# A change to a kernel

A Trainium2 kernel in raw Bass. Each change is traced through the code before it is run; then its result is given, and at the end why.

## The inputs

The reference program's inputs, by name, type and shape:

~~~text
L0_attn_x: float32 [8, 512, 128]
L0_attn_Wq: float32 [128, 128]
L0_attn_bq: float32 [128]
L0_attn_Wk: float32 [128, 128]
L0_attn_bk: float32 [128]
L0_attn_Wv: float32 [128, 128]
L0_attn_bv: float32 [128]
L0_attn_Wp: float32 [128, 128]
L0_attn_bp: float32 [128]
L0_attn_lambda_q1: float32 [8, 1, 8]
L0_attn_lambda_k1: float32 [8, 1, 8]
L0_attn_lambda_q2: float32 [8, 1, 8]
L0_attn_lambda_k2: float32 [8, 1, 8]
L0_ffn_router_weight: float32 [8, 128]
L0_ffn_ff_pre_act_weight: float32 [8, 512, 128]
L0_ffn_gate_weight: float32 [8, 512, 128]
L0_ffn_ff_post_act_weight: float32 [8, 128, 512]
L1_attn_W_K: float32 [16, 64, 128]
L1_attn_W_Q: float32 [16, 64, 128]
L1_attn_W_V: float32 [16, 64, 128]
L1_attn_W_O: float32 [128, 1024]
L1_ffn_router_w: float32 [128, 8]
L1_ffn_router_bias: float32 []
L1_ffn_gate_w: float32 [8, 128, 64]
L1_ffn_up_w: float32 [8, 128, 64]
L1_ffn_down_w: float32 [8, 64, 128]
L1_ffn_s_gate_w: float32 [128, 256]
L1_ffn_s_up_w: float32 [128, 256]
L1_ffn_s_down_w: float32 [256, 128]
~~~

## The kernel

This version passes the check below. Parts that the changes do not touch are left out, as marked.

~~~python
from collections import Counter
import numpy as np
import concourse.bass as bass
from concourse import mybir
from concourse.alu_op_type import AluOpType as ALU
F32 = mybir.dt.float32
F32R = mybir.dt.float32r
BF16 = mybir.dt.bfloat16
I32 = mybir.dt.int32
U32 = mybir.dt.uint32
ACT = mybir.ActivationFunctionType
AX = mybir.AxisListType
NB = 8
NT = 32
E = 8
# ... lines 16 to 42 left out
UNITS = [(b, r, qb) for b in range(NB) for r in range(8) for qb in (3, 0, 2, 1)]
NU = len(UNITS)
# ... lines 45 to 51 left out
    def wait_ge(self, sem, value):
        if value > self.seen.get(sem.name, 0):
            self.e.wait_ge(sem, value)
            self.seen[sem.name] = value
class Signal:
    def __init__(self, nc, name, marks, step=1):
        self.sem = nc.alloc_semaphore(name)
        self.marks = list(marks)
        self.value = {m: step * (i + 1) for i, m in enumerate(self.marks)}
        self.no = {m: i for i, m in enumerate(self.marks)}
        self.step = step
        self.n = 0
    def inc(self, *mark):
        assert self.marks[self.n] == mark, (self.sem.name, self.marks[self.n], mark)
        self.n += 1
        return self.sem, self.step
    def at(self, *mark):
        return self.sem, self.value[mark]
# ... lines 70 to 73 left out
    def inc(self):
        self.n += 1
        return self.sem, 1
    def last(self):
        return self.sem, self.n
class Load:
    def __init__(self, nc, name):
        self.sem = nc.alloc_semaphore(name)
        self.n = 0
    def inc(self):
        self.n += 1
        return self.sem, 16
    def at(self, n):
        return self.sem, 16 * n
def schedule():
# ... lines 89 to 94 left out
        if kind in "qk":
# ... lines 96 to 99 left out
    def add(kind, *key):
        units.append((kind, key))
        for k in EMPTIED.get(kind, ()):
            units.append((k, key))
# ... lines 104 to 138 left out
    def table(h):
        for kind in ("table", "spans", "lines", "rows_of"):
# ... lines 141 to 195 left out
        if at in (9, 13):
# ... lines 197 to 209 left out
    for n, more in enumerate(([("k", 1)], [("low", "k", 1)], [("v", 1), ("zero", 1)], [])):
# ... lines 211 to 287 left out
    def qk_weights():
# ... lines 289 to 381 left out
    add("outward", NP_ - 1)
# ... lines 383 to 386 left out
    def beside_round(k, b):
        if k == 2 and b > 0:
            add("op1", b - 1)
        if k == 5 and b + 1 < NB:
            add("turn1", b + 1)
        if k == 7 and b > 0:
# ... lines 393 to 398 stand in the diff
                add("v1", to, n // 2, n % 2)
    def after_round(k, b):
        if k == 2 and b + 1 < NB:
            add("ln", "c", b + 1)
        if k == 3 and b + 1 < NB:
            add("apply", "c", b + 1)
        if b > 0:
            if k == 5:
                add("ln", "d", b - 1)
            elif k == 6:
                add("apply", "d", b - 1)
            elif k == 11:
                add("likely", "d", b - 1)
            elif k == 12:
                add("bias", b - 1)
                add("top", "d", b - 1)
            elif k == 13:
# ... lines 416 to 423 stand in the diff
        yield
        add("apply", "d", NB - 1)
        yield
        add("rturn1", NB - 1)
        yield
        add("logits", "d", NB - 1)
        yield
        add("likely", "d", NB - 1)
        add("bias", NB - 1)
        add("top", "d", NB - 1)
# ... lines 434 to 441 stand in the diff
        b, k = x // 16, x % 16
        u, p, z = 2 * x, 2 * x - 2, (x - 3) // 2
        now, old = x < NU // 2, 0 <= p < NU
        if now:
            if k == 8 and b + 2 < NB:
                back = returned(b + 2)
            add("scores1", u)
            add("scores1", u + 1)
            add("soft", u)
            add("exp1", u, 0)
            r = 8 * b + k // 2 + 1
            if k % 2 == 0 and r < 8 * NB:
                add("heads", r // 8, r % 8, 0)
# ... lines 455 to 466 left out
        if x % 2 and 0 <= z < NU // 4:
            for kb in range(4):
                add("values", z, kb)
# ... lines 470 to 475 left out
        if old:
            add("turnp", p + 1, 0)
            add("turnp", p + 1, 1)
        if now:
            for _ in range(2):
# ... lines 481 to 497 stand in the diff
def program(nc, T, out):
    order = schedule()
    def of(*kinds):
        if len(kinds) == 1:
            return [key for kind, key in order if kind == kinds[0]]
        return [(kind, *key) for kind, key in order if kind in kinds]
    PE, DVE, ACTE, POOL, SP = (Engine(e) for e in (nc.tensor, nc.vector, nc.scalar, nc.gpsimd, nc.sync))
    V, S, G, M, Q = nc.vector, nc.scalar, nc.gpsimd, nc.tensor, nc.sync
    def sb(name, shape, dt=F32):
        return nc.alloc_sbuf_tensor(name, shape, dt)
    def dram(name, shape, dt=F32):
        return nc.dram_tensor(name, shape, dt, kind="Internal").ap()
    def whole(t):
        return t[tuple(slice(None) for _ in t.shape)]
    ar1 = sb("ar1", [128, 16384])
    ar2 = sb("ar2", [128, 8192])
# ... lines 514 to 518 left out
    ar1r, ar2r = all_r[:, 0:16384], all_r[:, 16384:24576]
# ... lines 520 to 522 left out
    identr = nc.alloc_sbuf_tensor("identr", [128, 128], F32R)
    identf = identr[:, :].bitcast(F32)
# ... lines 525 to 531 left out
    lam = sb("lam", [8, 4, 8])
# ... lines 533 to 535 left out
    xnT = [sb(f"xnT{i}", [128, 512]) for i in range(2)]
# ... lines 537 to 539 left out
    bank = [nc.alloc_psum_tensor(f"bank{i}", [128, 512], F32) for i in range(4)]
    pS = [nc.alloc_psum_tensor(f"pS{i}", [128, 1024], F32) for i in range(2)]
    misc = bank[3]
# ... lines 543 to 548 left out
    rd, rp, rsrt, rg, rq, rpx, rsel, rw, rpos, rf0, rf1 = (rr[:, n] for n in range(11))
# ... lines 550 to 569 left out
    gw1, uw1, dw1 = sb("gw1", [128, 768]), sb("uw1", [128, 768]), sb("dw1", [128, 6, 128])
    rt1, rb1 = sb("rt1", [128, E]), sb("rb1", [128, 1])
    nm1, den1, rd1 = (sb(n, [128, 8]) for n in ("nm1", "den1", "rd1"))
    xT4 = sb("xT4", [128, 4096])
# ... lines 574 to 600 left out
    sg = [ar1[:, 4096 + 256 * i:4352 + 256 * i] for i in range(4)]
    eo = [ar1[:, 5120 + 256 * i:5376 + 256 * i] for i in range(2)]
    wx_rows = T["wx"].rearrange("e p m f -> (e p) (m f)")
    row_bank = bank[2]
    pg = [pS[i // 2][:, 512 * (i % 2):512 * (i % 2) + 512] for i in range(4)]
    po = [bank[0], bank[1]]
    gat = [[ar2[:, 6656 + 256 * i + 128 * n:6784 + 256 * i + 128 * n] for n in range(2)] for i in range(NGR)]
    wqk = [res[:, :], oT[:, :]] + [att[i][:, :, :].rearrange("p t d -> p (t d)") for i in range(2)]
    zT = ar2[:, 0:4096].rearrange("p (r n) -> p r n", r=8)
    v1 = [ar1[:, 4096 * i:4096 * i + 4096].rearrange("p (k f) -> p k f", k=4) for i in range(2)]
    yT = [[ar1[:, 8192 + 1024 * i + 512 * a:8704 + 1024 * i + 512 * a] for a in range(2)] for i in range(2)]
    pr_, pr_r = ([a[:, 10240 + 512 * i:10752 + 512 * i] for i in range(7)] + [c[:, 7680:8192]]
                 for a, c in ((ar1, ar2), (ar1r, ar2r)))
# ... lines 614 to 622 stand in the diff
        return slice(4 * b, 4 * b + 4)
    def over(a, b):
        return a[:, B4(b), None].broadcast_to([128, 4, E])
    def flat(a, b):
        return a[:, B4(b), :].rearrange("p t e -> p (t e)")
    def every(a):
        return a[:, :, None].broadcast_to([128, E, NT])
# ... lines 630 to 636 stand in the diff
    misc_uses = []
    for kind, key in order:
        if kind == "k" and key == (0,):
            continue
        if kind == "heads" and keys_apart(*key):
# ... lines 642 to 653 stand in the diff
    def misc_free(*use):
        if use not in misc_before:
            return s_full.sem, 0
        was = misc_before[use]
        if use[0] == "place" and was[0] == "shift":
            was = misc_before[was]
        return (s_mact if was in s_mact.value else s_mdve).at(*was)
    s_id = Signal(nc, "consts", [(n,) for n in ("zero_id", "ones", "half", "identf", "zrow", "mask0",
# ... lines 662 to 709 left out
    s_key = Signal(nc, "keys1", [k for k in of("heads") if keys_apart(*k)])
    s_key_taken = Signal(nc, "keys1_taken", s_key.marks)
    s_s1 = Signal(nc, "scores1", [(u, a) for (u,) in of("scores1") for a in range(2)])
    s_m1 = Signal(nc, "maxima1", s_s1.marks)
    s_e1 = Signal(nc, "exps1", s_s1.marks)
    s_r1 = Signal(nc, "recips1", of("norm"))
    s_p1 = Signal(nc, "probs1", [(u, a) for (u,) in of("norm") for a in range(2)])
    s_t1 = Signal(nc, "probs_turned", of("turnp"))
    s_ta = Signal(nc, "turned_by_act", [k for k in of("turnp") if k[1] == 0])
    s_td = Signal(nc, "turned_by_dve", [k for k in of("turnp") if k[1] == 1])
    s_v = Signal(nc, "values1", of("values"))
    s_z = Signal(nc, "z_taken", [k for k in of("values") if k[1] == 3])
    s_w1 = Signal(nc, "gates1", of("weigh1"))
# ... lines 723 to 734 stand in the diff
    a_dq, a_dk, a_dm, a_st, a_ones, a_ms, a_eo = (
        [Load(nc, f"a_{n}{i}") for i in range(2)] for n in ("dq", "dk", "dm", "st", "ones", "ms", "eo"))
    a_zero = [Load(nc, f"a_zero{b}") for b in range(NB)]
# ... lines 738 to 743 stand in the diff
        return a_sc[sc_ring(b)].at(8 if b == NB - 1 else 8 * (b // 2 + 1))
    def list_of(b):
        return int(b >= EARLY)
    def weights_col(p):
        h, w, n = PASSES[p]
        return n if w == 256 else PAIRS[h] + n
# ... lines 750 to 763 left out
    XN = {"p": "turn", "c": "turn1"}
    xn_users = [(XN[k[1]], k[2]) for k in of("apply", "scale") if k[1] in XN and (k[0] == "apply" or k[3] == 0)]
    def xn_free(stage, b):
        n = xn_users.index((XN[stage], b))
        return s_full.at(*xn_users[n - 1]) if n else (s_full.sem, 0)
    def low_done(what, b):
        return s_kfree.at(0) if (what, b) == ("k", 0) else s_mdve.at(what, b)
# ... lines 771 to 776 stand in the diff
        if stage == "r":
            return s_mdve.at("op", b)
        if stage == "c":
            return s_comb.at(b, 3)
        return s_mdve.at("op1", b)
    def sync_program():
        def load(sem, dst, src):
            Q.dma_start(dst, src).then_inc(*sem.inc())
        def begin():
            load(a_x[0], x[:, 0:4, :], xin[:, 0:4, :])
            for dst, src in ((w0, "W0"), (bqk, "bqk"), (bvp, "bvp"), (lam, "lam")):
# ... lines 788 to 791 left out
        def late(n):
            if n == 0:
                SP.wait_ge(*stacked(0))
                SP.wait_ge(*stacked(1))
# ... lines 796 to 804 left out
        def qk_weights(a):
            if a == 0:
                SP.wait_ge(*low_done("k", NB - 1))
            elif a == 1:
                SP.wait_ge(*s_full.at("fin", NG - 1))
            else:
                SP.wait_ge(*s_full.at("at", NB - 4 + a))
            load(a_wqk, wqk[a], T["wqk1"][a])
        def q_rows(b):
            i = b % 2
            if b >= 2:
                SP.wait_ge(*stacked(4 * b - 5))
            SP.wait_ge(*s_hi.at("q", b))
            Q.dma_start(dq[i][:, 0:8, :], qkp[0][:, 0, :]).then_inc(*a_dq[i].inc())
            SP.wait_ge(*low_done("q", b))
            Q.dma_start(dq[i][:, 8:16, :], qkp[0][:, 1, :]).then_inc(*a_dq[i].inc())
        def k_rows(b):
# ... lines 822 to 824 left out
            if b >= 2:
                SP.wait_ge(*stacked(4 * b - 5))
            SP.wait_ge(*s_hi.at("k", b))
            for a in (0, 2):
                Q.dma_start(dk[i][:, 8 * a:8 * a + 8, :], qkp[1][:, 0, :]).then_inc(*a_dk[i].inc())
            SP.wait_ge(*low_done("k", b))
            Q.dma_start(dk[i][:, 8:16, :], qkp[1][:, 1, :]).then_inc(*a_dk[i].inc())
        def shift(Gr):
            i = Gr % 2
            SP.wait_ge(*s_mact.at("shift", Gr))
            if Gr >= 2:
                SP.wait_ge(*a_ms[i].at(2 * (Gr // 2)))
            Q.dma_start(dm[i], mT[i]).then_inc(*a_dm[i].inc())
        def clear(b, half):
            SP.wait_ge(*s_id.at("zrow"))
            h = list_of(b)
            at = 512 * (b - EARLY * h)
            rows = rows_in[h].rearrange("(e n) d -> e n d", e=E)[4 * half:4 * half + 4, at:at + 512, :]
            Q.dma_start(rows.rearrange("e (p r) d -> p e (r d)", p=128),
                        zrow[:, None, :].broadcast_to([128, 4, 512])).then_inc(*a_zero[b].inc())
        def outward(p):
            i, (h, w, n) = p % 2, PASSES[p]
            at = 128 * rows_col(p)
# ... lines 848 to 861 stand in the diff
        for b in range(NB):
            SP.wait_ge(*a_out[b].at(1))
    def tensor_program():
        def turned(src, use):
            PE.wait_ge(*misc_free(*use))
            PE.wait_ge(*s_id.at("identf"))
            for t, s in enumerate(src[:, 128 * t:128 * t + 128] for t in range(4)):
                ins = M.transpose(misc[:, 128 * t:128 * t + 128].bitcast(F32R), s, identr[:, :])
            ins.then_inc(*s_full.inc(*use))
        def turn(b):
            PE.wait_ge(*normed("p", b))
            turned(xn_r, ("turn", b))
        def q_rows(b):
            PE.wait_ge(*s_mact.at("turn", b))
            PE.wait_ge(*a_w0.at(4))
            PE.wait_ge(*misc_free("q", b))
            M.matmul(misc[:, :], w0[:, 0, :], xnT[b % 2][:, :], start=True, stop=True).then_inc(*s_full.inc("q", b))
        def k_rows(b):
            if b == 0:
                M.matmul(bank[0][:, :], w0[:, 1, :], xnT[0][:, :], start=True, stop=True).then_inc(*s_k0.inc(0))
                return
            PE.wait_ge(*misc_free("k", b))
            M.matmul(misc[:, :], w0[:, 1, :], xnT[b % 2][:, :], start=True, stop=True).then_inc(*s_full.inc("k", b))
        def v_rows(b):
            i = b % 2
            PE.wait_ge(*misc_free("v", b))
# ... lines 888 to 891 left out
        def lam_():
            PE.wait_ge(*s_nlv.at("dve"))
            PE.wait_ge(*s_id.at("ones"))
            PE.wait_ge(*misc_free("lam"))
            M.matmul(misc[:, 0:1], onesf[0:8, :], lamw[:, 23:24], start=True, stop=True).then_inc(*s_full.inc("lam"))
        def scores(Gr, c):
# ... lines 898 to 901 left out
            if n >= 3:
                PE.wait_ge(*s_mx.at(*s_mx.marks[n - 3]))
            M.matmul(bS[n % 3], qst[b % 2][rows, i, 128 * qb:128 * qb + 128], kst[b % 2][rows, i, :], start=True,
                     stop=True).then_inc(*s_sc.inc(Gr, c))
        def shift(Gr):
            i = Gr % 2
            PE.wait_ge(*s_mp.at(Gr))
            PE.wait_ge(*misc_free("shift", Gr))
            PE.wait_ge(*s_id.at("identf"))
            M.transpose(misc[0:32, 0:128].bitcast(F32R), mp[i][:, :, :].rearrange("p q c -> p (q c)").bitcast(F32R),
                        identr[:, :]).then_inc(*s_full.inc("shift", Gr))
        def exp_(Gr, kb, j):
# ... lines 914 to 917 left out
            if n >= 3:
                PE.wait_ge(*s_ex.at(*s_ex.marks[n - 3]))
# ... lines 920 to 923 left out
        def pv(Gr, kb, j):
            b, g = Gr // 4, Gr % 4
            PE.wait_ge(*s_mdve.at("v", b))
# ... lines 927 to 931 left out
        def fin(Gr):
            PE.wait_ge(*s_oT.at(Gr))
            turned(oT_r, ("fin", Gr))
        def at(b):
            PE.wait_ge(*s_diff.at(b))
            turned(att_r[b % 2], ("at", b))
        def op(b):
            PE.wait_ge(*s_mact.at("at", b))
            PE.wait_ge(*misc_free("op", b))
# ... lines 941 to 944 left out
        def rturn(b):
            PE.wait_ge(*normed("r", b))
            turned(xs_r[b % 2], ("rturn", b))
        def logits(stage, b):
            if stage == "r":
                PE.wait_ge(*s_mact.at("rturn", b))
                PE.wait_ge(*a_rt.at(1))
                xT, w = xsT[:, :], rt0
            else:
                PE.wait_ge(*s_mact.at("rturn1", b))
# ... lines 955 to 960 left out
        def place(b):
# ... lines 962 to 970 left out
        def table(h):
# ... lines 972 to 999 left out
        def outward(p):
# ... lines 1001 to 1012 left out
        def spread(what):
# ... lines 1014 to 1019 left out
            PE.wait_ge(*misc_free(*use))
            M.matmul(misc[:, 0:src.shape[-1]], onesf[:, :], src, start=True, stop=True).then_inc(*s_full.inc(*use))
        def tied():
            af = eq.rearrange("p e t -> p (e t)")
            PE.wait_ge(*s_tied.at("eq"))
            PE.wait_ge(*misc_free("tied"))
            M.matmul(misc[:, 0:256], ustrict[:, :], af, start=True, stop=True)
            M.matmul(misc[:, 256:512], onesf[:, :], af, start=True, stop=True).then_inc(*s_full.inc("tied"))
        def turn1(b):
            PE.wait_ge(*normed("c", b))
            turned(xn_r, ("turn1", b))
        def v1_(b, t, n):
            PE.wait_ge(*s_mact.at("turn1", b))
            PE.wait_ge(*a_w1.at(7))
            lhs, rhs = xnT[b % 2][:, 128 * t:128 * t + 128], wv1[:, 512 * n:512 * n + 512]
            if b == 0 and n:
# ... lines 1036 to 1039 left out
                M.matmul(bank[2][:, :], lhs, rhs, start=True, stop=True).then_inc(*s_b2.inc(b, t, n))
            else:
                PE.wait_ge(*misc_free("v1", b, t, n))
                M.matmul(misc[:, :], lhs, rhs, start=True, stop=True).then_inc(*s_full.inc("v1", b, t, n))
        def heads(b, r, a):
            PE.wait_ge(*s_mact.at("turn1", b))
# ... lines 1046 to 1055 left out
            PE.wait_ge(*misc_free("heads", b, r, a))
            M.matmul(misc[:, :], wqk[2 * a + r // 4][:, 128 * k:128 * k + 128], xnT[b % 2][:, :], start=True,
                     stop=True).then_inc(*s_full.inc("heads", b, r, a))
        def scores1(u):
            b, r, qb = UNITS[u]
            s, w, i = u % 2, 128 * (qb + 1), (8 * b + r) % 2
            if u % 4 == 0:
                PE.wait_ge(*s_mdve.at("heads", b, r, 0))
# ... lines 1064 to 1072 left out
        def turnp(u, a):
# ... lines 1074 to 1076 left out
            if u:
                PE.wait_ge(*(s_td if a else s_ta).at(u - 1, a))
# ... lines 1079 to 1085 left out
        def values(pair, kb):
            b, r, i = pair // 8, pair % 8, pair % 2
            PE.wait_ge(*s_ta.at(4 * pair + 3, 0))
            PE.wait_ge(*s_td.at(4 * pair + 3, 1))
            PE.wait_ge(*s_mdve.at("v1", b, 3, 0))
            if b:
                PE.wait_ge(*s_mact.at("v1", b, 3, 1))
# ... lines 1093 to 1098 left out
            for a in range(2):
                h = 2 * r + a
                w = pT4[i][:, 3 - kb, 128 * (kb + 1):640] if a else pT4[i][:, kb, 0:128 * (4 - kb)]
                ins = M.matmul(bank[2][64 * a:64 * a + 64, 128 * kb:512], v1[b % 2][:, kb, 64 * h:64 * h + 64], w,
                               start=(kb == 0), stop=(kb == 3))
            ins.then_inc(*s_v.inc(pair, kb))
        def op1(b):
            PE.wait_ge(*s_z.at(8 * b + 7, 3))
            PE.wait_ge(*misc_free("op1", b))
            for t in range(4):
                for r in range(8):
                    ins = M.matmul(misc[:, 128 * t:128 * t + 128], zT[:, r, 128 * t:128 * t + 128], wo1[:, r, :],
                                   start=(r == 0), stop=(r == 7))
            ins.then_inc(*s_full.inc("op1", b))
# ... lines 1113 to 1168 stand in the diff
    c_dve_lam = (nc.alloc_semaphore("lam_min"), 1)
    LN_SET = {"p": 0, "c": 0, "r": 1, "d": 1}
    def scalar_program():
        def turn(b):
            ACTE.wait_ge(*s_full.at("turn", b))
            if b >= 2:
                ACTE.wait_ge(*s_full.at("v", b - 2))
            S.copy(xnT[b % 2][:, :], misc[:, :]).then_inc(*s_mact.inc("turn", b))
        def q_rows(b):
# ... lines 1178 to 1180 left out
            S.activation(qkp[0][:, 0, :].bitcast(F32R), misc[:, :], ACT.Identity,
                         bias=bqk[:, 0:1]).then_inc(*s_hi.inc("q", b))
        def k_rows(b):
            if b == 0:
# ... lines 1185 to 1188 left out
                for a in (0, 2):
                    S.dma_start(dk[0][:, 8 * a:8 * a + 8, :], qkp[1][:, 0, :]).then_inc(*a_dk[0].inc())
                ACTE.wait_ge(*low_done("k", 0))
                S.dma_start(dk[0][:, 8:16, :], qkp[1][:, 1, :]).then_inc(*a_dk[0].inc())
# ... lines 1193 to 1212 left out
        def lam_():
            ACTE.wait_ge(*c_dve_lam)
            S.activation(lamw[:, 20:22], lamw[:, 18:20], ACT.Exp).then_inc(*s_lam.inc("act"))
        def zero(i):
            if i:
                ACTE.wait_ge(*s_id.at("zrow"))
                S.copy(ar1r[32:64, 8192:16384].rearrange("p (m n) -> p m n", n=512),
                       zrow[32:64, None, :].broadcast_to([32, 16, 512])).then_inc(*s_za.inc(0))
        def consts():
            ACTE.wait_ge(*s_id.at("zrow"))
            for h in range(2):
                S.dma_start(rows_out[h][ROWS[h]:ROWS[h] + 1, :], zrow[0:1, 0:128]).then_inc(*a_zr.inc())
        def shift(Gr):
            i = Gr % 2
            ACTE.wait_ge(*s_full.at("shift", Gr))
            if Gr >= 2:
                ACTE.wait_ge(*a_dm[i].at(Gr // 2))
            S.copy(mT[i], misc[0:32, 0:128]).then_inc(*s_mact.inc("shift", Gr))
        def exp_(Gr, kb, j):
            n = s_st.no[Gr, kb, j]
            ACTE.wait_ge(*s_st.at(Gr, kb, j))
            S.activation(pt[n % NPT], bST[n % 3], ACT.Exp, scale=QK_SCALE).then_inc(*s_ex.inc(Gr, kb, j))
        def take(Gr):
            ACTE.wait_ge(*s_pv.at(Gr, 3, 3))
            if Gr:
                ACTE.wait_ge(*s_full.at("fin", Gr - 1))
            S.copy(oT[:, :], bO[:, :]).then_inc(*s_oT.inc(Gr))
        def at(b):
            ACTE.wait_ge(*s_full.at("at", b))
            if b:
                ACTE.wait_ge(*s_full.at("op", b - 1))
            S.copy(aT[:, :], misc[:, :]).then_inc(*s_mact.inc("at", b))
        def rturn(b):
            ACTE.wait_ge(*s_full.at("rturn", b))
            if b:
                ACTE.wait_ge(*s_full.at("logits", "r", b - 1))
            S.copy(xsT[:, :], misc[:, :]).then_inc(*s_mact.inc("rturn", b))
        def logits(stage, b):
            ACTE.wait_ge(*s_mdve.at("logits", stage, b))
            S.activation(rd[:, B4(b), :], rd[:, B4(b), :], ACT.Exp).then_inc(*s_lexp.inc(stage, b))
        def place(b):
            ACTE.wait_ge(*s_full.at("place", b))
            S.copy(flat(rpos, b), misc[:, 128:160]).then_inc(*s_mact.inc("place", b))
        def xturn(p):
# ... lines 1257 to 1260 left out
            S.copy(xeT[p % 2][:, 0:w], row_bank[:, 0:w]).then_inc(*s_xeT.inc(p))
        def hidden(p, f):
            w = PASSES[p][1]
            ACTE.wait_ge(*s_hid.at(p, f))
            S.activation(sg[f][:, 0:w], pg[f][:, 256:256 + w], ACT.Silu).then_inc(*s_silu.inc(p, f))
        def outward(p):
# ... lines 1267 to 1270 left out
            S.copy(eo[i][:, 0:w], po[i][:, 0:w]).then_inc(*s_eo.inc(p))
        def turn1(b):
            ACTE.wait_ge(*s_full.at("turn1", b))
# ... lines 1274 to 1278 left out
            S.copy(xnT[b % 2][:, :], misc[:, :]).then_inc(*s_mact.inc("turn1", b))
        def v1_(b, t, n):
# ... lines 1281 to 1283 left out
            if b >= 2:
                ACTE.wait_ge(*s_v.at(8 * (b - 1) - 1, 3))
# ... lines 1286 to 1289 left out
            if b == 0:
                ACTE.wait_ge(*s_b2.at(0, t, 1))
                S.copy(o, bank[2][:, :]).then_inc(*s_b2_taken.inc(0, t, 1))
            else:
                ACTE.wait_ge(*s_full.at("v1", b, t, n))
                S.copy(o, misc[:, :]).then_inc(*s_mact.inc("v1", b, t, n))
        def heads(b, r, a):
# ... lines 1297 to 1301 left out
            S.copy(yT[n % 2][1], bank[2][:, :]).then_inc(*s_key_taken.inc(b, r, 1))
        def warm_():
            S.activation(warm[:, 2:3], warm[:, 0:1], ACT.Exp)
        def exp1(u, a):
# ... lines 1306 to 1310 left out
        def turnp(u, a):
# ... lines 1312 to 1316 left out
            S.copy(o[:, :, 0:128],
                   tbank[0][:, 0:w].rearrange("p (t n) -> p t n", n=128)).then_inc(*s_ta.inc(u, 0))
        def values(pair, kb):
            if kb < 3:
                return
            ACTE.wait_ge(*s_v.at(pair, 3))
            S.copy(zT[:, pair % 8, :], bank[2][:, :]).then_inc(*s_z.inc(pair, 3))
# ... lines 1324 to 1356 stand in the diff
    def vector_program():
        def after():
            DVE.wait_ge(*c_dve.last())
        ln_before = {}
        for sets in ("pc", "rd"):
            those = [k for k in lns if k[0] in sets]
# ... lines 1363 to 1384 left out
        def apply(stage, b):
# ... lines 1386 to 1394 left out
            else:
                dst = xs[0]
                if b:
                    DVE.wait_ge(*s_full.at("rturn1", b - 1))
# ... lines 1399 to 1404 left out
        def ones_of_v():
            for i in range(2):
                V.memset(ar2[:, 2048 * i:2048 * i + 2048], 0.0).then_inc(*c_dve.inc())
                after()
                V.memset(vst[i][:, :, :, 8:9], 1.0).then_inc(*s_v1s.inc(i))
        def low_part(what, b, src):
# ... lines 1411 to 1414 left out
            ins.then_inc(*(s_kfree.inc(0) if (what, b) == ("k", 0) else s_mdve.inc(what, b)))
        def low(what, b):
            low_part(what, b, bank[0] if (what, b) == ("k", 0) else misc)
        def v_rows(b):
# ... lines 1419 to 1423 left out
            V.tensor_tensor(vst[i][:, :, :, 0:8], misc[:, :].rearrange("p (t h d) -> p t h d", t=4, h=16),
                            bvp[:, 0, :].rearrange("p (h d) -> p h d", d=8)[:, None, :, :]
                            .broadcast_to([128, 4, 16, 8]), ALU.add).then_inc(*s_mdve.inc("v", b))
        def lam_():
# ... lines 1428 to 1440 left out
            DVE.wait_ge(*s_full.at("lam"))
            V.tensor_copy(nlv[:, :], misc[:, 0:1]).then_inc(*s_mdve.inc("lam"))
# ... lines 1443 to 1459 left out
        def fin(Gr):
# ... lines 1461 to 1481 left out
        def logits(stage, b):
# ... lines 1483 to 1515 left out
        def place(b):
# ... lines 1517 to 1533 left out
        def table(h):
# ... lines 1535 to 1539 left out
            V.tensor_copy(n_all, misc[:, 0:8]).then_inc(*s_mdve.inc("table", h))
# ... lines 1541 to 1646 left out
        tau, cnt, hit = (rs8[:, 8 * n:8 * n + 8] for n in range(3))
# ... lines 1648 to 1688 left out
            V.tensor_reduce(cnt, eg, AX.X, ALU.add).then_inc(*s_try.inc("more"))
        def more():
            DVE.wait_ge(*s_full.at("more"))
            V.tensor_copy(hit, misc[:, 0:8]).then_inc(*s_mdve.inc("more"))
        def tied():
# ... lines 1694 to 1710 left out
        def back(n):
# ... lines 1712 to 1714 left out
            V.tensor_tensor(rq, f, rw, ALU.mult).then_inc(*c_dve.inc())
# ... lines 1716 to 1743 left out
        def v1_(b, t, n):
# ... lines 1745 to 1747 left out
            if b >= 2:
                DVE.wait_ge(*s_v.at(8 * (b - 1) - 1, 3))
# ... lines 1750 to 1753 left out
            V.tensor_copy(v1[b % 2][:, t, 0:512], misc[:, :]).then_inc(*s_mdve.inc("v1", b, t, 0))
        def heads(b, r, a):
# ... lines 1756 to 1758 left out
            DVE.wait_ge(*s_full.at("heads", b, r, a))
            if n >= 2:
                DVE.wait_ge(*s_s1.at(4 * (n - 2) + 3, 1))
            V.tensor_copy(yT[n % 2][a], misc[:, :]).then_inc(*s_mdve.inc("heads", b, r, a))
        def soft(u):
            w = 128 * (UNITS[u][2] + 1)
            DVE.wait_ge(*s_id.at("mask"))
# ... lines 1766 to 1771 left out
        def norm(u):
# ... lines 1773 to 1777 left out
        def turnp(u, a):
# ... lines 1779 to 1782 left out
            V.tensor_copy(pT4[i][:, 3 - qb:4, w:w + 128],
                          tbank[1][:, 0:w].rearrange("p (t n) -> p t n", n=128)).then_inc(*s_td.inc(u, 1))
        def op1(b):
            xt = x[:, B4(b), :]
            DVE.wait_ge(*s_full.at("op1", b))
            V.tensor_tensor(xt, misc[:, :].rearrange("p (t d) -> p t d", t=4), xt,
                            ALU.add).then_inc(*s_mdve.inc("op1", b))
        def weigh1(b):
            B = B4(b)
            DVE.wait_ge(*s_sel.at("d", b))
            V.tensor_tensor(rq[:, B, :], rp[:, B, :], rsel[:, B, :], ALU.mult).then_inc(*c_dve.inc())
            after()
            V.tensor_reduce(r32[0][:, B], rq[:, B, :], AX.X, ALU.add).then_inc(*c_dve.inc())
            after()
            V.tensor_scalar(r32[1][:, B], r32[0][:, B], 1e-20, None, ALU.add).then_inc(*c_dve.inc())
            after()
# ... lines 1799 to 1816 stand in the diff
                "bias": bias, "top": top, "chosen": chosen, "place_": place, "rows_at": rows_at, "table_": table,
# ... lines 1818 to 1824 stand in the diff
    def pool_program():
        def after():
            POOL.wait_ge(*c_pool.last())
        def begin():
            G.memset(identf[:, :], 0.0).then_inc(*s_id.inc("zero_id"))
            G.memset(onesf[:, :], 1.0).then_inc(*s_id.inc("ones"))
            G.memset(mhalf[:, :], -0.5).then_inc(*s_id.inc("half"))
            POOL.wait_ge(*s_id.at("zero_id"))
            G.affine_select(out=identr[:, :], in_=identr[:, :], compare_op=ALU.not_equal, fill=1.0, base=0,
                            pattern=[[-1, 128]], channel_multiplier=1).then_inc(*s_id.inc("identf"))
# ... lines 1835 to 1844 left out
        def zero(i):
            if i == 0:
                POOL.wait_ge(*s_id.at("identf"))
                G.memset(zero_rows(0, 1), 0.0).then_inc(*s_zp.inc(0))
                ones(0)
                G.memset(zrow[:, :], 0.0).then_inc(*s_id.inc("zrow"))
        def consts():
            G.memset(maskf[:, :], 0.0).then_inc(*s_id.inc("mask0"))
            POOL.wait_ge(*s_id.at("mask0"))
            G.affine_select(out=maskf[:, 384:512], in_=maskf[:, 384:512], compare_op=ALU.is_ge, fill=NEG, base=0,
                            pattern=[[-1, 128]], channel_multiplier=1).then_inc(*s_id.inc("mask"))
            G.affine_select(out=ustrict[:, :], in_=onesf[:, :], compare_op=ALU.is_gt, fill=0.0, base=0,
                            pattern=[[1, 128]], channel_multiplier=-1).then_inc(*s_id.inc("ustrict"))
            G.memset(warm[:, :], 0.0).then_inc(*s_id.inc("warm"))
            POOL.wait_ge(*s_id.at("warm"))
            G.memset(zero_rows(1, 1), 0.0).then_inc(*s_zp.inc(1))
            POOL.wait_ge(*s_zp.at(1))
        def ln(stage, b):
            mv, ve, rstd, nm = ln_sets[LN_SET[stage]][1:5]
            POOL.wait_ge(*s_var.at(stage, b))
            POOL.wait_ge(*s_id.at("half"))
            G.tensor_scalar(ve[:, :], mv[:, :, 1], LN_EPS, None, ALU.add).then_inc(*c_pool.inc())
# ... lines 1867 to 1870 left out
            if by_act:
                after()
                G.tensor_tensor(ve[:, :], mv[:, :, 0], rstd[:, :], ALU.mult).then_inc(*c_pool.inc())
                after()
                G.tensor_scalar(nm[:, :], ve[:, :], -1.0, None, ALU.mult).then_inc(*s_rstd.inc(stage, b))
# ... lines 1876 to 1883 left out
        def stack(b, m):
# ... lines 1885 to 1902 left out
            heads = src.bitcast(F32R).rearrange("(i a) c n -> a c i n", a=2)
            G.dma_start(dst[64 * a + 16 * n:64 * a + 16 * n + rows, pairs, :],
                        heads[a][of_:of_ + rows, pairs, :]).then_inc(*sem.inc())
        def parts(Gr):
# ... lines 1907 to 1909 left out
            if Gr >= 2:
                POOL.wait_ge(*s_full.at("shift", Gr - 2))
            G.tensor_copy(mp[i][:, :, 0:4].bitcast(F32R), mv_).then_inc(*c_pool.inc())
# ... lines 1913 to 1915 left out
        def land(Gr):
# ... lines 1917 to 1920 left out
            heads = dm[i].bitcast(F32R).rearrange("(q c i a) n -> a c i q n", q=4, c=2, a=2)
            for a in range(2):
                G.dma_start(qst[b % 2][64 * a + 32:64 * a + 34, 2 * g:2 * g + 2, :]
                            .rearrange("c i (q n) -> c i q n", q=4), heads[a]).then_inc(*a_ms[i].inc())
        def chosen(stage, b):
            B, K = B4(b), (2 if stage == "r" else 4)
            POOL.wait_ge(*s_eq.at(stage, b))
            G.tensor_tensor(rpx[:, B, :], rpx[:, B, :], over(r32[3], b), ALU.add).then_inc(*c_pool.inc())
            after()
            G.tensor_scalar(rpx[:, B, :], rpx[:, B, :], K + 0.5, None, ALU.is_lt).then_inc(*c_pool.inc())
            after()
            G.tensor_tensor(rq[:, B, :], rpx[:, B, :], rq[:, B, :], ALU.mult).then_inc(*c_pool.inc())
            after()
            G.tensor_tensor(rsel[:, B, :], rg[:, B, :], rq[:, B, :], ALU.add).then_inc(*s_sel.inc(stage, b))
# ... lines 1935 to 1944 left out
        def place(b):
# ... lines 1946 to 1948 left out
            POOL.wait_ge(*s_mact.at("place", b))
# ... lines 1950 to 1953 left out
            G.tensor_tensor(rg[:, B, :], rf0[:, B, :], rd[:, B, :], ALU.mult).then_inc(*s_pick.inc(b, 0))
            G.tensor_tensor(rq[:, B, :], rf1[:, B, :], rd[:, B, :], ALU.mult).then_inc(*s_pick.inc(b, 1))
# ... lines 1956 to 1996 left out
        def fetch(b, t, n):
# ... lines 1998 to 2010 left out
            G.indirect_dma_start(
                gat[t][n], None, rows_out[h],
                bass.IndirectOffsetOnAxis(ap=idx[n][:, 4 * b + t:4 * b + t + 1],
                                          axis=0)).then_inc(*a_ga[t].inc())
        def norm(u):
            w, c = 128 * (UNITS[u][2] + 1), 2 * (u % 4)
            POOL.wait_ge(*s_r1.at(u))
# ... lines 2018 to 2034 stand in the diff
    sync_program()
    tensor_program()
    scalar_program()
    vector_program()
    pool_program()
def layout(inputs):
# ... lines 2041 to 2046 left out
    r["bvp"] = c(np.broadcast_to(np.stack([f["L0_attn_bv"], f["L0_attn_bp"]])[None], (128, 2, 128)))
# ... lines 2048 to 2085 left out
~~~

## The check

Each version is built for the chip and then run in the instruction-level simulator with its race detector on. The run must end, and the outputs must be finite and agree with the reference within bounds. A version can fail by a data race, a semaphore race, a deadlock, NaN or inf, wrong values, a read of memory that it has not written, or a refusal by the build. The simulator fills memory that was never written with NaN and refuses most reads of bytes that still belong to an earlier tile.

## Change 1, to the kernel above

~~~diff
--- before.py
+++ after.py
@@ -393,6 +393,8 @@
             add("rturn1", b - 1)
         if k == 9 and b > 0:
             add("logits", "d", b - 1)
+        if k == 11 and b > 1:
+            add("gturn", b - 2)
         for late, to in ((0, b + 1), (16, b)):
             if k + late in V1_AT and 0 < to < NB:
                 n = V1_AT.index(k + late)
@@ -416,8 +418,9 @@
                 add("chosen", "d", b - 1)
         if k == 4 and b > 1:
             add("weigh1", b - 2)
+        if b == NB - 1 and k in (12, 13):
+            add("gates_in", k - 12)
     def last_route():
-        add("weigh1", NB - 2)
         add("op1", NB - 1)
         yield
         add("ln", "d", NB - 1)
@@ -434,8 +437,11 @@
         yield
         add("chosen", "d", NB - 1)
         yield
-        add("weigh1", NB - 1)
-        yield
+        for b in (NB - 2, NB - 1):
+            add("weigh1", b)
+            yield
+            add("gturn", b)
+            yield
     V1_AT = (6, 8, 10, 12, 13, 14, 15, 16)
     back = returned(1)
     for x in range(NU // 2 + 5):
@@ -481,17 +487,16 @@
                 next(back, None)
             after_round(k, b)
     proj = last_route()
-    for t in range(NT + 2):
-        if t < NT:
-            add("gate", t)
-        if 0 <= t - 2 < NT:
-            add("down", t - 2)
-        if t < NT:
-            add("gate2", t)
-        next(proj, None)
-        if 0 <= t - 1 < NT:
-            add("turn4", t - 1)
-        if t == 26:
+    for b in range(NB + 1):
+        for c in range(6):
+            if b < NB:
+                add("gate", b, c)
+                next(proj, None)
+                if c == 4 and b >= 1 and b + 1 < NB:
+                    add("gates_in", b + 1)
+            if b > 0 and c in (2, 3, 4, 5):
+                add("down", 4 * b - 6 + c)
+        if b == NB - 3:
             for x in proj:
                 pass
     return units
@@ -614,9 +619,12 @@
     pT = [ar1[:, 13824:16384], ar2[:, 4096:6656]]
     pT4 = [t.rearrange("p (k n) -> p k n", k=4) for t in pT]
     tbank = [bank[0], bank[1]]
-    sr = [ar1[:, 768 * i:768 * i + 768] for i in range(2)]
-    aa, aa_r = ([a[:, 2048 + 768 * i:2816 + 768 * i] for i in range(2)] for a in (ar1, ar1r))
-    aaT = [ar1[:, 4096 + 768 * i:4864 + 768 * i].rearrange("p (c n) -> p c n", c=6) for i in range(2)]
+    gw = [ar1[:, 2048 * i:2048 * i + 2048].rearrange("p (c n) -> p c n", c=4) for i in range(2)]
+    aa = [ar1[:, 8192 + 3072 * i:11264 + 3072 * i].rearrange("p (c n) -> p c n", c=6) for i in range(2)]
+    sr = [ar2[:, 6656:7168], ar2[:, 7168:7680], xnT[0][:, :]]
+    gu = [[pS[i][:, 512 * a:512 * a + 512] for a in range(2)] for i in range(2)] + [[bank[i][:, :] for i in range(2)]]
+    gT = [sb(f"gT{i}", [32, 128]) for i in range(2)]
+    gd = [dram(f"gd{b}", [E, 512]) for b in range(NB)]
     xin = T["x"].rearrange("(t p) d -> p t d", p=128)
     oview = out.rearrange("(t p) d -> p t d", p=128)
     def B4(b):
@@ -630,7 +638,7 @@
     def by_expert(a):
         return a.rearrange("p t e -> p e t")
     c_pe, c_dve, c_act, c_pool = (Chain(nc, n) for n in ("own_pe", "own_dve", "own_act", "own_pool"))
-    BY_ACT = ("turn", "shift", "at", "rturn", "place", "turn1", "rturn1")
+    BY_ACT = ("turn", "shift", "at", "rturn", "place", "turn1", "rturn1", "gturn")
     BY_DVE = ("q", "k", "v", "lam", "fin", "op", "logits", "table", "hit", "more", "tied", "heads", "op1", "down")
     def keys_apart(b, r, a):
         return a == 1 and 8 * b + r >= 2
@@ -642,12 +650,12 @@
             continue
         if kind == "v1" and (key[2] == 0 or key[0] > 0):
             misc_uses.append(("v1", *key))
-        elif kind == "turn4":
-            misc_uses.append(("turn4", *key))
+        elif kind == "down" and key[0] % 2 == 0:
+            continue
         elif kind in BY_ACT or kind in BY_DVE:
             misc_uses.append((kind, *key))
     s_full = Signal(nc, "misc_full", misc_uses)
-    s_mact = Signal(nc, "misc_by_act", [m for m in misc_uses if m[0] in BY_ACT or m[0] == "turn4"
+    s_mact = Signal(nc, "misc_by_act", [m for m in misc_uses if m[0] in BY_ACT
                                         or (m[0] == "v1" and m[3] == 1)])
     s_mdve = Signal(nc, "misc_by_dve", [m for m in misc_uses if m[0] in BY_DVE or (m[0] == "v1" and m[3] == 0)])
     misc_before = dict(zip(misc_uses[1:], misc_uses))
@@ -723,12 +731,9 @@
     s_g = Signal(nc, "gate_up", of("gate"))
     s_gs = Signal(nc, "gate_silu", of("gate"))
     s_gm = Signal(nc, "gate_times", of("gate"))
-    s_g2 = Signal(nc, "gate_up2", of("gate2"))
-    s_gs2 = Signal(nc, "gate_silu2", of("gate2"))
-    s_gm2 = Signal(nc, "gate_times2", of("gate2"))
-    s_aw = Signal(nc, "gate_weighed", of("gate2"))
-    s_t4 = Signal(nc, "gate_turned", of("turn4"))
-    s_t4a = Signal(nc, "gate_turned_taken", of("turn4"))
+    s_aw = Signal(nc, "gate_weighed", [k for k in of("gate") if k[1] < 4])
+    s_down = Signal(nc, "down", [k for k in of("down") if k[0] % 2 == 0])
+    s_y = Signal(nc, "down_added", s_down.marks)
     a_x = [Load(nc, f"a_x{b}") for b in range(NB)]
     a_w0, a_rt, a_cst, a_w1, a_wqk, a_zr = (Load(nc, f"a_{n}") for n in ("w0", "rt", "cst", "w1", "wqk", "zr"))
     a_zq, a_st0 = Load(nc, "a_zq"), Load(nc, "a_st_first")
@@ -738,6 +743,8 @@
     a_sc = [Load(nc, f"a_sc{i}") for i in range(3)]
     a_wx, a_xe, a_ga = ([Load(nc, f"a_{n}{i}") for i in range(NWS)] for n in ("wx", "xe", "ga"))
     a_out = [Load(nc, f"a_out{b}") for b in range(NB)]
+    a_gd = [Load(nc, f"a_gd{b}") for b in range(NB)]
+    a_gw = [Load(nc, f"a_gw{i}") for i in range(2)]
     def sc_ring(b):
         return 2 if b == NB - 1 else b % 2
     def scattered(b):
@@ -771,6 +778,8 @@
     def keys_done(b, r):
         return (s_key_taken if keys_apart(b, r, 1) else s_mdve).at(*((b, r, 1) if keys_apart(b, r, 1)
                                                                      else ("heads", b, r, 1)))
+    def down_full(t):
+        return s_full.at("down", t) if t % 2 else s_down.at(t)
     def hidden_last(p):
         return s_hid.at(p, 3)
     def x_done(b, stage):
@@ -848,14 +857,30 @@
             SP.wait_ge(*s_eo.at(p))
             Q.dma_start(rows_out[h][at:at + w, :].rearrange("(t p) d -> p t d", p=128),
                         eo[i][:, 0:w].rearrange("p (t d) -> p t d", d=128)).then_inc(*a_eo[i].inc())
+        def gates_out(b):
+            SP.wait_ge(*s_mact.at("gturn", b))
+            Q.dma_start(gd[b].rearrange("e (t n) -> t e n", t=4), gT[b % 2][:, :]).then_inc(*a_gd[b].inc())
+        def gates_in(b):
+            i = b % 2
+            SP.wait_ge(*a_gd[b].at(1))
+            if b < 2:
+                SP.wait_ge(*s_v.at(8 * (NB - 1) - 1, 3))
+            else:
+                SP.wait_ge(*s_aw.at(b - 2, 3))
+            experts = gd[b].rearrange("(c a) n -> a c n", a=2)
+            for a in range(2):
+                Q.dma_start(gw[i][64 * a:64 * a + 64, :, :],
+                            experts[a][None, :, :].broadcast_to([64, 4, 512])).then_inc(*a_gw[i].inc())
         def down(t):
             if t % 4 == 3:
                 b = t // 4
+                SP.wait_ge(*s_y.at(t - 1))
                 SP.wait_ge(*s_mdve.at("down", t))
                 Q.dma_start(oview[:, B4(b), :], x[:, B4(b), :]).then_inc(*a_out[b].inc())
         begin()
         mine = {"late": late, "q": q_rows, "k": k_rows, "shift_": shift, "clear": clear,
-                "outward": outward, "wqk": qk_weights, "down": down}
+                "outward": outward, "wqk": qk_weights, "gturn": gates_out,
+                "gates_in": gates_in, "down": down}
         for kind, key in order:
             if kind in mine:
                 mine[kind](*key)
@@ -1113,56 +1138,44 @@
         def rturn1(b):
             PE.wait_ge(*normed("d", b))
             turned(xs_r[0], ("rturn1", b))
-        def gate(t):
-            i = t % 2
-            xt = xT4[:, 128 * t:128 * t + 128]
-            PE.wait_ge(*s_mact.at("rturn1", t // 4))
-            if t >= 2:
-                PE.wait_ge(*s_gm.at(t - 2))
-            else:
+        def gturn(b):
+            PE.wait_ge(*s_w1.at(b))
+            PE.wait_ge(*misc_free("gturn", b))
+            PE.wait_ge(*s_id.at("identf"))
+            M.transpose(misc[0:32, 0:128], flat(rw, b), identf).then_inc(*s_full.inc("gturn", b))
+        def gate(b, c):
+            n = 6 * b + c
+            i = n % 3
+            xt = xT4[:, 512 * b:512 * b + 512]
+            PE.wait_ge(*s_mact.at("rturn1", b))
+            if n >= 3:
+                PE.wait_ge(*s_gm.at(*s_gm.marks[n - 3]))
+            elif i < 2:
                 PE.wait_ge(*s_m1.at(NU - 2 + i, 1))
-            M.matmul(pS[i][:, 0:512], xt, gw1[:, 0:512], start=True, stop=True)
-            M.matmul(pS[i][:, 512:1024], xt, uw1[:, 0:512], start=True, stop=True).then_inc(*s_g.inc(t))
-        def gate2(t):
-            i = t % 2
-            xt = xT4[:, 128 * t:128 * t + 128]
-            if t >= 2:
-                PE.wait_ge(*s_gm2.at(t - 2))
-            else:
-                PE.wait_ge(*(s_td if i else s_ta).at(NU - 1, i))
-            M.matmul(bank[i][:, 0:256], xt, gw1[:, 512:768], start=True, stop=True)
-            M.matmul(bank[i][:, 256:512], xt, uw1[:, 512:768], start=True, stop=True).then_inc(*s_g2.inc(t))
-        def turn4(t):
-            i = t % 2
-            PE.wait_ge(*s_aw.at(t))
-            PE.wait_ge(*s_gm2.at(t))
-            if t:
-                PE.wait_ge(*s_t4a.at(t - 1))
+            else:
+                PE.wait_ge(*s_ta.at(NU - 1, 0))
+                PE.wait_ge(*s_td.at(NU - 1, 1))
+            M.matmul(gu[i][0], gw1[:, 128 * c:128 * c + 128], xt, start=True, stop=True)
+            M.matmul(gu[i][1], uw1[:, 128 * c:128 * c + 128], xt, start=True, stop=True).then_inc(*s_g.inc(b, c))
+        def down(t):
+            b, at = t // 4, 128 * (t % 4)
+            if t % 2:
+                PE.wait_ge(*misc_free("down", t))
+            elif t:
+                PE.wait_ge(*s_y.at(t - 2))
             else:
                 PE.wait_ge(*s_z.at(63, 3))
-            for c in range(4):
-                ins = M.transpose(bank[2][:, 128 * c:128 * c + 128].bitcast(F32R), aa_r[i][:, 128 * c:128 * c + 128],
-                                  identr[:, :])
-            ins.then_inc(*s_t4.inc(t))
-            PE.wait_ge(*misc_free("turn4", t))
-            for c in range(2):
-                ins = M.transpose(misc[:, 128 * c:128 * c + 128].bitcast(F32R),
-                                  aa_r[i][:, 512 + 128 * c:640 + 128 * c], identr[:, :])
-            ins.then_inc(*s_full.inc("turn4", t))
-        def down(t):
-            i = t % 2
-            PE.wait_ge(*s_t4a.at(t))
-            PE.wait_ge(*s_mact.at("turn4", t))
-            PE.wait_ge(*misc_free("down", t))
             for c in range(6):
-                ins = M.matmul(misc[:, 256:384], aaT[i][:, c, :], dw1[:, c, :], start=(c == 0), stop=(c == 5))
-            ins.then_inc(*s_full.inc("down", t))
+                PE.wait_ge(*(s_aw if c < 4 else s_gm).at(b, c))
+                ins = M.matmul(bank[2 + t % 2][:, 0:128], aa[b % 2][:, c, at:at + 128], dw1[:, c, :], start=(c == 0),
+                               stop=(c == 5))
+            ins.then_inc(*(s_full.inc("down", t) if t % 2 else s_down.inc(t)))
         mine = {"turn": turn, "q": q_rows, "k": k_rows, "v": v_rows, "lam": lam_, "scores": scores, "shift": shift,
                 "exp": exp_, "pv": pv, "fin": fin, "at": at, "op": op, "rturn": rturn, "logits": logits,
                 "place": place, "table": table, "xturn": xturn, "hidden": hidden, "outward": outward,
                 "spread": spread, "tied": tied, "turn1": turn1, "v1": v1_, "heads": heads,
-                "scores1": scores1, "turnp": turnp, "values": values, "op1": op1, "rturn1": rturn1, "gate": gate,
-                "gate2": gate2, "turn4": turn4, "down": down}
+                "scores1": scores1, "turnp": turnp, "values": values, "op1": op1, "rturn1": rturn1, "gturn": gturn,
+                "gate": gate, "down": down}
         for kind, key in order:
             if kind in mine:
                 mine[kind](*key)
@@ -1324,33 +1337,22 @@
         def rturn1(b):
             ACTE.wait_ge(*s_full.at("rturn1", b))
             S.copy(xT4[:, 512 * b:512 * b + 512], misc[:, :]).then_inc(*s_mact.inc("rturn1", b))
-        def gate(t):
-            i = t % 2
-            ACTE.wait_ge(*s_g.at(t))
-            if t >= 2:
-                ACTE.wait_ge(*s_gm2.at(t - 2))
-            else:
-                ACTE.wait_ge(*s_v.at(63, 3))
-            S.activation(sr[i][:, 0:512], pS[i][:, 0:512], ACT.Silu).then_inc(*s_gs.inc(t))
-        def gate2(t):
-            i = t % 2
-            ACTE.wait_ge(*s_g2.at(t))
-            S.activation(sr[i][:, 512:768], bank[i][:, 0:256], ACT.Silu).then_inc(*s_gs2.inc(t))
-        def turn4(t):
-            i = t % 2
-            ACTE.wait_ge(*s_t4.at(t))
-            if t >= 2:
-                ACTE.wait_ge(*s_full.at("down", t - 2))
-            S.copy(aaT[i][:, 0:4, :],
-                   bank[2][:, :].rearrange("p (c n) -> p c n", c=4)).then_inc(*s_t4a.inc(t))
-            ACTE.wait_ge(*s_full.at("turn4", t))
-            S.copy(aaT[i][:, 4:6, :],
-                   misc[:, 0:256].rearrange("p (c n) -> p c n", c=2)).then_inc(*s_mact.inc("turn4", t))
+        def gturn(b):
+            ACTE.wait_ge(*s_full.at("gturn", b))
+            if b >= 2:
+                ACTE.wait_ge(*a_gd[b - 2].at(1))
+            S.copy(gT[b % 2][:, :], misc[0:32, 0:128]).then_inc(*s_mact.inc("gturn", b))
+        def gate(b, c):
+            n = 6 * b + c
+            ACTE.wait_ge(*s_g.at(b, c))
+            if n >= 3:
+                ACTE.wait_ge(*s_gm.at(*s_gm.marks[n - 3]))
+            S.activation(sr[n % 3], gu[n % 3][0], ACT.Silu).then_inc(*s_gs.inc(b, c))
         mine = {"turn_": turn, "q": q_rows, "k": k_rows, "scale": scale, "lam": lam_, "zero": zero, "consts": consts,
                 "shift_": shift, "exp": exp_, "take": take, "at_": at, "rturn_": rturn, "lexp": logits, "place_": place,
                 "xturn": xturn, "hidden": hidden, "outward": outward, "turn1": turn1, "v1": v1_, "heads": heads, "warm": warm_,
-                "exp1": exp1, "turnp": turnp, "values": values, "rturn1": rturn1, "gate": gate,
-                "gate2": gate2, "turn4": turn4}
+                "exp1": exp1, "turnp": turnp, "values": values, "rturn1": rturn1, "gturn": gturn,
+                "gate": gate}
         for kind, key in order:
             if kind in mine:
                 mine[kind](*key)
@@ -1799,18 +1801,16 @@
             V.reciprocal(r32[2][:, B], r32[1][:, B]).then_inc(*c_dve.inc())
             after()
             V.tensor_tensor(rw[:, B, :], rq[:, B, :], over(r32[2], b), ALU.mult).then_inc(*s_w1.inc(b))
-        def gate2(t):
-            i = t % 2
-            DVE.wait_ge(*s_gs.at(t))
-            if t >= 2:
-                DVE.wait_ge(*s_full.at("turn4", t - 2))
-            V.tensor_tensor(aa[i][:, 0:512], pS[i][:, 512:1024], sr[i][:, 0:512], ALU.mult).then_inc(*s_gm.inc(t))
-            DVE.wait_ge(*s_gs2.at(t))
-            V.tensor_tensor(aa[i][:, 512:768], bank[i][:, 256:512], sr[i][:, 512:768],
-                            ALU.mult).then_inc(*s_gm2.inc(t))
+        def gate(b, c):
+            n = 6 * b + c
+            DVE.wait_ge(*s_gs.at(b, c))
+            if b >= 2:
+                DVE.wait_ge(*down_full(4 * b - 5))
+            V.tensor_tensor(aa[b % 2][:, c, :], gu[n % 3][1], sr[n % 3], ALU.mult).then_inc(*s_gm.inc(b, c))
         def down(t):
-            DVE.wait_ge(*s_full.at("down", t))
-            V.tensor_tensor(x[:, t, :], misc[:, 256:384], x[:, t, :], ALU.add).then_inc(*s_mdve.inc("down", t))
+            DVE.wait_ge(*down_full(t))
+            V.tensor_tensor(x[:, t, :], bank[2 + t % 2][:, 0:128], x[:, t, :],
+                            ALU.add).then_inc(*(s_mdve.inc("down", t) if t % 2 else s_y.inc(t)))
         mine = {"ln": ln, "ln2": ln2, "apply": apply, "ones_of_v": ones_of_v, "low": low,
                 "v_": v_rows, "lam": lam_, "zero": zero, "consts": consts,
                 "scores": scores, "fin_": fin, "diff": diff, "op_": op, "logits_": logits, "likely": likely,
@@ -1818,7 +1818,7 @@
                 "spans": spans, "lines": lines, "rows_of": rows_of, "locate": locate, "hidden": hidden, "weigh": weigh, "try": try_, "count": count,
                 "hit": hit_, "over": over_, "more": more, "tied": tied, "keep": keep, "back": back, "share": share, "combine": combine,
                 "v1": v1_, "heads": heads, "soft": soft, "norm": norm, "turnp": turnp, "op1": op1,
-                "weigh1": weigh1, "gate2": gate2, "down": down}
+                "weigh1": weigh1, "gate": gate, "down": down}
         for kind, key in order:
             if kind in mine:
                 mine[kind](*key)
@@ -2018,17 +2018,18 @@
             for a in range(2):
                 p = pr_[(2 * u + a) % NP][:, 0:w]
                 G.tensor_scalar(p, p, rd1[:, c + a:c + a + 1], 1.0, ALU.mult, ALU.mult).then_inc(*s_p1.inc(u, a))
-        def gate2(t):
-            POOL.wait_ge(*s_gm.at(t))
-            POOL.wait_ge(*s_w1.at(t // 4))
-            av = aa[t % 2][:, 0:512].rearrange("p (e n) -> p e n", e=E)
-            G.tensor_tensor(av, av, rw[:, t, :][:, :, None].broadcast_to([128, E, 64]),
-                            ALU.mult).then_inc(*s_aw.inc(t))
+        def gate(b, c):
+            if c >= 4:
+                return
+            POOL.wait_ge(*a_gw[b % 2].at(2 * (b // 2 + 1)))
+            POOL.wait_ge(*s_gm.at(b, c))
+            G.tensor_tensor(aa[b % 2][:, c, :], aa[b % 2][:, c, :], gw[b % 2][:, c, :],
+                            ALU.mult).then_inc(*s_aw.inc(b, c))
         begin()
         mine = {"ln_": ln, "ln2": ln2, "bias_x": bias_x, "zero": zero, "consts": consts, "ones": ones, "stack": stack, "parts": parts,
                 "land": land, "choose": chosen, "ahead": ahead,
                 "pick": place, "number": rows_at, "scatter": scatter, "rows": rows, "weights": weights,
-                "fetch": fetch, "norm": norm, "gate2": gate2}
+                "fetch": fetch, "norm": norm, "gate": gate}
         for kind, key in order:
             if kind in mine:
                 mine[kind](*key)
~~~

### Trace

1. The diff, hunk by hunk.
   - Schedule: `gturn` joins at k 11, `gates_in` 0 and 1 at b 7, k 12 and 13. `weigh1(6)` moves into `last_route`. The last loop becomes gate(b, c) with `down` one block behind.
   - Buffers: `gw` on ar1 0:4096, `aa` on ar1 8192:14336, `sr` on ar2 6656:7680 and `xnT[0]`, `gu` on pS and banks 0 and 1, new `gT` and DRAM `gd`.
   - misc bookkeeping: `gturn` joins BY_ACT, even `down` leaves misc, `turn4` goes.
   - Semaphores: `s_down`, `s_y`, `a_gd`, `a_gw` come; `s_g2`, `s_gs2`, `s_gm2`, `s_t4`, `s_t4a` go.
   - SP, PE, ACT, DVE and Pool bodies are rewritten to match.

2. Schedule by hand. `down` gets `4 * b - 6 + c` for c 2..5: b=1 gives 0..3, b=4 gives 12..15, b=8 gives 28..31. Every t appears once. In `last_route` the printed steps reach weigh1(6) near the 8th `next`, gturn(6) the 9th, weigh1(7) the 10th, gturn(7) the 11th. The 11th follows gate(1,4); the drain after b=5 bounds it in any case. `gates_in(7)` comes at b=6, c=4, so each `gates_in` has its `gturn` earlier on SP. weigh1(b-2) at k 4 precedes gturn(b-2) at k 11.

3. Layout of the gates. `flat(rw, b)` is [128, 32] with column 8t+e, so the transpose gives row 8t+e, column token. `gd[b].rearrange("e (t n) -> t e n", t=4)` walks t, e, n in that order, 4096 elements on both sides. Is a 3-D destination with a 2-D source accepted? The passing `Q.dma_start(dk[i][:, 8:16, :], qkp[1][:, 1, :])` has those ranks. On the way back `experts[a]` has c stepping two experts, so partition 64a+j, chunk c holds expert 2c+a. Hidden column 128c+64a+j belongs to that expert, since the old code grouped 512 as (e 64). The match is exact.

4. The transpose operands: `misc[0:32, 0:128]`, `flat(rw, b)` and `identf` are all F32, output and input alike. The Trainium skill's PSUM page says transposes write the input dtype, and it records an fp32 transpose. The waits are `s_w1.at(b)`, misc free and identf. Legal and ordered.

5. Products. `gw1[:, 128c:128c+128]` stationary and `xT4` [128,512] moving give hidden by token, 512 fp32, one bank. `down` takes `aa[b % 2][:, c, at:at+128]` against `dw1[:, c, :]`, giving token by feature, six terms, start on c=0. Chunks 4 and 5 stay unweighted, as the old 512:768 was. Values agree.

6. PSUM of the gates. gate(0,0) uses pS[0] after `s_m1.at(254, 1)`, gate(0,1) pS[1] after 255, gate(0,2) banks 0 and 1 after both `s_ta` and `s_td` of 255. gate(0,3), n=3, waits `s_gm` mark 0, and DVE had waited `s_gs`, so both readers are done. Middle n=27 waits mark 24, last n=47 waits mark 44. DVE has only one PSUM input, `gu[n % 3][1]`. No bank is shared between a writer and a live reader.

7. Does `aa` land on live data? aa[0] chunks 0..3 are 8192:10240, which is yT; chunks 4 and 5 are pr_ 0 and 1. aa[1] is 11264:14336, which is pr_ 2..6 and the first 512 of pT[0]. Their last readers are scores1, turnp and values, all PE. x ends at 132, values(63) comes at x=129, so all precede gate(0,0) on PE. The TensorE page states that matmuls complete in program order; DVE reaches aa through s_gs, and ACT through s_g. Closed although the old `s_v.at(63, 3)` wait on ACT is gone.

8. Does `gw` land on v1? Both slots lie in ar1 0:4096, v1[0], used by even blocks. The last is b=6, pairs 48..55. `gates_in` waits `s_v.at(55, 3)`. v1 of block 7 is in 4096:8192. Enough, and values(55) is scheduled well before b 7, k 12.

9. `sr`: xnT[0] is last read by PE for block 6, before gate(0,2), so s_g(0,2) orders the ACT write. ar2 6656:7680 lies between pT[1], ending at 6656, and `c[:, 7680:8192]`. `gat` held it in the first layer; the x it produced feeds everything after. Any other user in the left-out buffer lines cannot be seen. Reuse waits gm(n-3).

10. `gw` reuse and counts. gates_in(2) waits aw(0,3), and Pool had waited `a_gw[0].at(2)`, value 32, before. Pool for b=2 waits at(4), 64; b=6 at(8), 128. Each wait is the full count, and no later increment can be in flight before it, so two DMAs sharing one semaphore do no harm. `gT[b % 2]` is rewritten after `a_gd[b - 2].at(1)`. The DRAM read waits `a_gd[b].at(1)`, as the DMA page requires.

11. `down` banks. Even t uses bank 2: t=0 waits `s_z.at(63, 3)`, t=2 waits s_y(0), t=30 waits s_y(28). Odd t uses misc via `misc_free`; the previous use at t=1 is gturn(6), held by `s_mact`. Even downs are skipped in misc_uses and incremented on s_down, so `inc` asserts meet marks in order. DVE mirrors this with s_y and s_mdve.

12. aa reuse: gate(2,c) on DVE waits down_full(3), gate(7,c) waits down_full(23). These are odd, PE order covers their even neighbours, and PE had waited s_aw for the Pool writes.

13. A cycle? SP reaches gturn(7) before gates_in(2). gturn(7) needs weigh1(7), hence Pool `chosen`. Pool before that holds gates of blocks 0 and 1, needing gates_in(0) and (1), already issued. PE down(0) needs gates of block 0 only. DVE down(1) needs PE down(1), which waits gturn(6) on ACT. No loop appears.

14. Output: SP waits s_y(t-1) and s_mdve(t), covering all four tiles of x. Growth is 1 KiB per partition for gT and seven semaphores net; neither total can be formed from the printed lines.

15. Weighing: no fault is found. The riskiest access is DVE writing `aa` over yT, pr_ and pT without its own wait, closed by `ACTE.wait_ge(*s_g.at(b, c))` after PE's in-order reads. Residual doubt rests on unseen users of ar2 6656:7680. The forecast is a pass.

Verdict before the run: it passes the check (chance of passing: 83 in 100).

### Result

The version passed the check. It also gave the right result on a Trainium2 chip.

## Why change 1 passed

A near version failed with a data race:

~~~text
PsumBankConflict: PSUM bank conflict (core 0): DVE READ(bank2) and the earlier PE WRITE(bank2) both use PSUM bank 2, partitions 0-31, and nothing orders them: the earlier instruction is PE instruction #5586 and engine DVE is only synchronized with PE instructions through #5578.
Prior Instruction I-9328 :  PE Matmult out=[dt.float32@bank2_set+128:[[512, 128], [1, 128]]] in=[dt.float32@dw1_set+640:[[768, 128], [1, 128]], dt.float32@ar1_set+10880:[[16384, 128], [1, 128]]] start_tensor_calc=False stop_tensor_calc=True tile_size=(128, 128) tile_position=(0, 0)  update:S[down]++1
[cut]
~~~

From that version to this one (the hunks that bear on the fault; 2 others are left out):

~~~diff
--- before.py
+++ after.py
@@ -640,5 +640,5 @@
     c_pe, c_dve, c_act, c_pool = (Chain(nc, n) for n in ("own_pe", "own_dve", "own_act", "own_pool"))
     BY_ACT = ("turn", "shift", "at", "rturn", "place", "turn1", "rturn1", "gturn")
-    BY_DVE = ("q", "k", "v", "lam", "fin", "op", "logits", "table", "hit", "more", "tied", "heads", "op1")
+    BY_DVE = ("q", "k", "v", "lam", "fin", "op", "logits", "table", "hit", "more", "tied", "heads", "op1", "down")
     def keys_apart(b, r, a):
         return a == 1 and 8 * b + r >= 2
@@ -651,4 +651,6 @@
         if kind == "v1" and (key[2] == 0 or key[0] > 0):
             misc_uses.append(("v1", *key))
+        elif kind == "down" and key[0] % 2 == 0:
+            continue
         elif kind in BY_ACT or kind in BY_DVE:
             misc_uses.append((kind, *key))
@@ -731,6 +733,6 @@
     s_gm = Signal(nc, "gate_times", of("gate"))
     s_aw = Signal(nc, "gate_weighed", [k for k in of("gate") if k[1] < 4])
-    s_down = Signal(nc, "down", of("down"))
-    s_y = Signal(nc, "down_added", of("down"))
+    s_down = Signal(nc, "down", [k for k in of("down") if k[0] % 2 == 0])
+    s_y = Signal(nc, "down_added", s_down.marks)
     a_x = [Load(nc, f"a_x{b}") for b in range(NB)]
     a_w0, a_rt, a_cst, a_w1, a_wqk, a_zr = (Load(nc, f"a_{n}") for n in ("w0", "rt", "cst", "w1", "wqk", "zr"))
@@ -1155,13 +1160,15 @@
         def down(t):
             b, at = t // 4, 128 * (t % 4)
-            if t >= 4:
-                PE.wait_ge(*s_y.at(t - 4))
+            if t % 2:
+                PE.wait_ge(*misc_free("down", t))
+            elif t:
+                PE.wait_ge(*s_y.at(t - 2))
             else:
                 PE.wait_ge(*s_z.at(63, 3))
             for c in range(6):
                 PE.wait_ge(*(s_aw if c < 4 else s_gm).at(b, c))
-                ins = M.matmul(bank[2][:, at:at + 128], aa[b % 2][:, c, at:at + 128], dw1[:, c, :], start=(c == 0),
+                ins = M.matmul(bank[2 + t % 2][:, 0:128], aa[b % 2][:, c, at:at + 128], dw1[:, c, :], start=(c == 0),
                                stop=(c == 5))
-            ins.then_inc(*s_down.inc(t))
+            ins.then_inc(*(s_full.inc("down", t) if t % 2 else s_down.inc(t)))
         mine = {"turn": turn, "q": q_rows, "k": k_rows, "v": v_rows, "lam": lam_, "scores": scores, "shift": shift,
                 "exp": exp_, "pv": pv, "fin": fin, "at": at, "op": op, "rturn": rturn, "logits": logits,
@@ -1799,10 +1806,10 @@
             DVE.wait_ge(*s_gs.at(b, c))
             if b >= 2:
-                DVE.wait_ge(*s_down.at(4 * b - 5))
+                DVE.wait_ge(*down_full(4 * b - 5))
             V.tensor_tensor(aa[b % 2][:, c, :], gu[n % 3][1], sr[n % 3], ALU.mult).then_inc(*s_gm.inc(b, c))
         def down(t):
-            at = 128 * (t % 4)
-            DVE.wait_ge(*s_down.at(t))
-            V.tensor_tensor(x[:, t, :], bank[2][:, at:at + 128], x[:, t, :], ALU.add).then_inc(*s_y.inc(t))
+            DVE.wait_ge(*down_full(t))
+            V.tensor_tensor(x[:, t, :], bank[2 + t % 2][:, 0:128], x[:, t, :],
+                            ALU.add).then_inc(*(s_mdve.inc("down", t) if t % 2 else s_y.inc(t)))
         mine = {"ln": ln, "ln2": ln2, "apply": apply, "ones_of_v": ones_of_v, "low": low,
                 "v_": v_rows, "lam": lam_, "zero": zero, "consts": consts,
~~~

The easiest break is the second-layer `down` path: PE fills one tile's sums while DVE adds the previous tile's. The near version kept all four tiles of a block in `bank[2][:, at:at + 128]`, with PE guarding the bank only by `s_y.at(t - 4)`, and for the first four tiles only by `s_z.at(63, 3)`. Disjoint columns do not help. The PSUM page forbids two engines in one bank and quadrant at once, and the message applies that rule.

Its PE output at `bank2_set+128` and its operand at `ar1_set+10880` give 8192 + 5·512 + 128: `aa[0]`, chunk 5, second tile of an even block. The pair is likely down(0) read by DVE against down(1) written by PE. DVE is synchronized through #5578. Two matmuls of gate(1,3) and six of down(1) make #5586, if ids count matmuls singly.

Here `bank[2 + t % 2][:, 0:128]` alternates banks. An even tile waits `s_y.at(t - 2)`, so DVE has finished with bank 2. An odd tile waits `misc_free("down", t)`, which names the previous user of bank 3, whether an odd `down` or `gturn`. While DVE reads tile t, the `down` matmuls of PE can write only the other of these two banks, since tile t + 2 waits for that read.

The trace in hindsight. The forecast was right. Step 11 decided it: even tiles in bank 2 behind `s_y.at(t - 2)`, odd tiles in misc behind `misc_free`, with gturn(6) before down(1). One statement is false: step 1 says that `weigh1(6)` moves into `last_route`, but the removed line `add("weigh1", NB - 2)` already stood at its start, so the call only moves later within that function. Step 2 places it correctly, and the verdict does not rest on the slip. Recounts agree: the 11th `next` follows gate(1,4), n=47 waits mark 44, values(55) falls at x=113, and the semaphores grow by 12 − 5 = 7. Step 15 ranked the `aa` overlay as the riskiest access, while the near version broke at the `down` bank. Step 9 rested on left-out buffer lines for ar2 6656:7680, and step 14 left the space and semaphore totals open. The pass shows no conflict reported there and that the build accepted both.

To carry over. When matmul outputs for successive tiles are packed into or split across PSUM banks, check for each tile that the wait before the PE write covers the last read by another engine of any column in that bank and quadrant, not just of the same columns, or that this read is itself ordered after the PE write.
